# Graph-attention stack: mask built on the Vector engine before the transpose, softmax row scaling moved to the Vector engine, fourth adjacency tile prefetched one iteration earlier

A Trainium2 kernel in raw Bass, reviewed for correctness before it was run.

## The reference

~~~python
import numpy as np
import jax
import jax.numpy as jnp
def _softmax(x, axis=-1):
    return jax.nn.softmax(x, axis=axis)
def _gelu(x):
    return jax.nn.gelu(x, approximate=True)
def _silu(x):
    return jax.nn.silu(x)
def _sigmoid(x):
    return jax.nn.sigmoid(x)
def _layernorm(x, axis=-1, eps=1e-05):
    m = jnp.mean(x, axis=axis, keepdims=True)
    v = jnp.var(x, axis=axis, keepdims=True)
    return (x - m) / jnp.sqrt(v + eps)
def _scatter_add(tgt, idx, src, axis=0):
    return tgt.at[idx].add(src)
def _segment_sum(src, seg, n):
    return jax.ops.segment_sum(src, seg, n)
kernel_name = 'mk_adj_preln_d4_adj_r2_f6c5da'
def setup_inputs(seed: int=0):
    np.random.seed(seed)
    _w = jnp.asarray
    def _rec_inputs():
        import jax
        import jax.numpy as jnp
        _gk = jax.random.key(seed)
        x = -0.0005146 + 1 * jax.random.normal(jax.random.fold_in(_gk, 1), (8, 1024, 128), jnp.float32)
        _w = (1.0 + jnp.arange(1024, dtype=jnp.float32)) ** (-0.5)
        _w = _w / _w.mean()
        _pij = jnp.clip(0.015625 * _w[:, None] * _w[None, :], 0.0, 1.0)
        _a = jax.random.uniform(jax.random.fold_in(_gk, 2), (8, 1024, 1024)) < _pij
        adj = _a.astype(jnp.int32)
        return (x, adj)
    x, adj = _rec_inputs()
    def _L0_gnn_setup():
        import jax, jax.numpy as jnp
        import numpy as np
        B, N, C, OUT, S = (4, 1024, 128, 128, 25)
        DENSITY = 0.008
        key = jax.random.key(seed)
        kA, kX, kW = jax.random.split(key, 3)
        A = jax.random.bernoulli(kA, DENSITY, (B, N, N)).astype(jnp.int32)
        X = jax.random.normal(kX, (B, N, C), dtype=jnp.float32)
        W = jax.random.normal(kW, (2 * C, OUT), dtype=jnp.float32) * np.float32(1.0 / np.sqrt(2 * C))
        b = jnp.zeros((OUT,), dtype=jnp.float32)
        return {'A': A, 'X': X, 'W': W, 'b': b}
    _L0_gnn_all = _L0_gnn_setup()
    _L0_gnn_in = {k: v for k, v in _L0_gnn_all.items() if k in ('W', 'b')}
    del _L0_gnn_all
    def _L1_gnn_setup():
        import jax, jax.numpy as jnp
        import numpy as np
        B, N, F_IN, F_OUT = (8, 1024, 128, 128)
        ALPHA = 0.2
        NEG_BIG = -9000000000000000.0
        key = jax.random.key(seed)
        k1, k2, k3, k4 = jax.random.split(key, 4)
        x = jax.random.normal(k1, (B, N, F_IN), dtype=jnp.float32)
        adj = jax.random.randint(k2, (B, N, N), 0, 2, dtype=jnp.int32)
        gain = 1.414
        lim_W = gain * np.sqrt(6.0 / (F_IN + F_OUT))
        W = jax.random.uniform(k3, (F_IN, F_OUT), dtype=jnp.float32, minval=-lim_W, maxval=lim_W)
        lim_a = gain * np.sqrt(6.0 / (2 * F_OUT + 1))
        a = jax.random.uniform(k4, (2 * F_OUT, 1), dtype=jnp.float32, minval=-lim_a, maxval=lim_a)
        return {'x': x, 'adj': adj, 'W': W, 'a': a}
    _L1_gnn_all = _L1_gnn_setup()
    _L1_gnn_in = {k: v for k, v in _L1_gnn_all.items() if k in ('W', 'a')}
    del _L1_gnn_all
    def _L2_gnn_setup():
        import jax, jax.numpy as jnp
        import numpy as np
        NEG_INF = -1000000000.0
        LEAKY_SLOPE = 0.2
        key = jax.random.key(seed)
        k1, k2, k3, k4 = jax.random.split(key, 4)
        B, N, D_in, D_out = (8, 1024, 128, 128)
        x = jax.random.normal(k1, (B, N, D_in), dtype=jnp.float32)
        adj_matrix = jax.random.randint(k2, (B, N, N), 0, 2, dtype=jnp.int32)
        W = jax.random.normal(k3, (D_out, D_in), dtype=jnp.float32) / np.sqrt(D_in)
        a = jax.random.normal(k4, (1, 2 * D_out), dtype=jnp.float32) / np.sqrt(2 * D_out)
        return {'x': x, 'adj_matrix': adj_matrix, 'W': W, 'a': a}
    _L2_gnn_all = _L2_gnn_setup()
    _L2_gnn_in = {k: v for k, v in _L2_gnn_all.items() if k in ('W', 'a')}
    del _L2_gnn_all
    def _L3_gnn_setup():
        import jax, jax.numpy as jnp
        import numpy as np
        BS, N, D, R = (16, 256, 128, 2)
        key = jax.random.key(seed)
        ks = jax.random.split(key, 9)
        s = 1.0 / np.sqrt(D)
        return {'encoded_spans': jax.random.normal(ks[0], (BS, N, D), dtype=jnp.float32), 'w_rel1': jax.random.normal(ks[1], (R, D, D), dtype=jnp.float32) * s, 'w_root1': jax.random.normal(ks[2], (D, D), dtype=jnp.float32) * s, 'b1': jnp.zeros((D,), dtype=jnp.float32), 'w_rel2': jax.random.normal(ks[3], (R, D, D), dtype=jnp.float32) * s, 'w_root2': jax.random.normal(ks[4], (D, D), dtype=jnp.float32) * s, 'b2': jnp.zeros((D,), dtype=jnp.float32), 'aug_adj': jax.random.randint(ks[5], (BS, N, N), 0, 16, dtype=jnp.int64), 'punct_graph': jax.random.randint(ks[6], (BS, N, N), 0, 16, dtype=jnp.int64)}
    _L3_gnn_all = _L3_gnn_setup()
    _L3_gnn_in = {k: v for k, v in _L3_gnn_all.items() if k in ('w_rel1', 'w_root1', 'b1', 'w_rel2', 'w_root2', 'b2')}
    del _L3_gnn_all
    return {'x': x, 'adj': adj, 'L0_gnn_W': _L0_gnn_in['W'], 'L0_gnn_b': _L0_gnn_in['b'], 'L1_gnn_W': _L1_gnn_in['W'], 'L1_gnn_a': _L1_gnn_in['a'], 'L2_gnn_W': _L2_gnn_in['W'], 'L2_gnn_a': _L2_gnn_in['a'], 'L3_gnn_w_rel1': _L3_gnn_in['w_rel1'], 'L3_gnn_w_root1': _L3_gnn_in['w_root1'], 'L3_gnn_b1': _L3_gnn_in['b1'], 'L3_gnn_w_rel2': _L3_gnn_in['w_rel2'], 'L3_gnn_w_root2': _L3_gnn_in['w_root2'], 'L3_gnn_b2': _L3_gnn_in['b2']}
def reference(x, adj, L0_gnn_W, L0_gnn_b, L1_gnn_W, L1_gnn_a, L2_gnn_W, L2_gnn_a, L3_gnn_w_rel1, L3_gnn_w_root1, L3_gnn_b1, L3_gnn_w_rel2, L3_gnn_w_root2, L3_gnn_b2):
    import jax
    import jax.numpy as jnp
    def _L0_gnn_ref(A, X, W, b):
        import jax, jax.numpy as jnp
        import numpy as np
        B, N, C, OUT, S = (4, 1024, 128, 128, 25)
        DENSITY = 0.008
        mask = A != 0
        neg_inf = jnp.float32(-jnp.inf)
        pri = -jnp.arange(N, dtype=jnp.float32)
        scores = jnp.where(mask, pri, neg_inf)
        vals, idx = jax.lax.top_k(scores, S)
        valid = vals > neg_inf
        feats = jax.vmap(lambda x, i: x[i])(X, idx)
        feats = jnp.where(valid[..., None], feats, neg_inf)
        agg = feats.max(axis=2)
        degree = mask.sum(axis=-1)
        agg = jnp.where((degree <= S)[..., None], jnp.maximum(agg, 0.0), agg)
        h = jnp.concatenate([X, agg], axis=-1)
        out = jax.nn.relu(jnp.einsum('bnf,fo->bno', h, W) + b)
        return out
    def _L1_gnn_ref(x, adj, W, a):
        import jax, jax.numpy as jnp
        import numpy as np
        B, N, F_IN, F_OUT = (8, 1024, 128, 128)
        ALPHA = 0.2
        NEG_BIG = -9000000000000000.0
        h = jnp.einsum('bnf,fo->bno', x, W)
        a1 = a[:F_OUT, 0]
        a2 = a[F_OUT:, 0]
        s1 = h @ a1
        s2 = h @ a2
        e = jax.nn.leaky_relu(s1[:, :, None] + s2[:, None, :], negative_slope=ALPHA)
        att = jnp.where(adj > 0, e, jnp.float32(NEG_BIG))
        att = jax.nn.softmax(att, axis=1)
        h_prime = jnp.einsum('bij,bjo->bio', att, h)
        return jax.nn.elu(h_prime)
    def _L2_gnn_ref(x, adj_matrix, W, a):
        import jax, jax.numpy as jnp
        import numpy as np
        NEG_INF = -1000000000.0
        LEAKY_SLOPE = 0.2
        h = jnp.einsum('bnd,od->bno', x, W)
        D = h.shape[-1]
        a_left, a_right = (a[0, :D], a[0, D:])
        e = (h @ a_left)[:, :, None] + (h @ a_right)[:, None, :]
        e = jnp.where(e > 0, e, LEAKY_SLOPE * e)
        e = jnp.where(adj_matrix == 0, NEG_INF, e)
        alpha = jax.nn.softmax(e, axis=-1)
        return jnp.einsum('bij,bjd->bid', alpha, h)
    def _L3_gnn_ref(encoded_spans, w_rel1, w_root1, b1, w_rel2, w_root2, b2, aug_adj, punct_graph):
        import jax, jax.numpy as jnp
        import numpy as np
        BS, N, D, R = (16, 256, 128, 2)
        mask_punct = (punct_graph == 1) & (aug_adj != 1)
        mask_aug = aug_adj == 1
        masks = jnp.stack([mask_punct, mask_aug]).astype(encoded_spans.dtype)
        deg = jnp.maximum(masks.sum(axis=2), 1.0)[..., None]
        def conv(x, w_rel, w_root, b):
            out = jnp.einsum('bnd,de->bne', x, w_root) + b
            for r in range(R):
                agg = jnp.einsum('bij,bid->bjd', masks[r], x) / deg[r]
                out = out + jnp.einsum('bjd,de->bje', agg, w_rel[r])
            return out
        h = jax.nn.elu(conv(encoded_spans, w_rel1, w_root1, b1))
        h = jax.nn.elu(conv(h, w_rel2, w_root2, b2))
        return h
    h = jnp.maximum(_layernorm(x, axis=-1), 0.0)
    x = x + _L0_gnn_ref(adj, h, L0_gnn_W, L0_gnn_b)
    h = jnp.maximum(_layernorm(x, axis=-1), 0.0)
    x = x + _L1_gnn_ref(h, adj, L1_gnn_W, L1_gnn_a)
    h = jnp.maximum(_layernorm(x, axis=-1), 0.0)
    x = x + _L2_gnn_ref(h, adj, L2_gnn_W, L2_gnn_a)
    h = jnp.maximum(_layernorm(x, axis=-1), 0.0)
    x = x + _L3_gnn_ref(h, L3_gnn_w_rel1, L3_gnn_w_root1, L3_gnn_b1, L3_gnn_w_rel2, L3_gnn_w_root2, L3_gnn_b2, adj, adj)
    return x
_drawn_inputs = setup_inputs
def setup_inputs(seed=0):
    import zlib
    import numpy as np
    out = dict(_drawn_inputs(seed))
    spreads = {'L0_gnn_b': (0.0, 0.1), 'L3_gnn_b1': (0.0, 0.1), 'L3_gnn_b2': (0.0, 0.1)}
    factors = {'L2_gnn_a': 2.867}
    for name, (base, spread) in spreads.items():
        noise = np.random.default_rng([zlib.crc32(name.encode()), seed]).standard_normal(out[name].shape)
        drawn = base * np.exp(spread * noise) if base else spread * noise
        out[name] = jnp.asarray(drawn.astype(out[name].dtype))
    for name, factor in factors.items():
        out[name] = (out[name] * factor).astype(out[name].dtype)
    return out
~~~

## The kernel before

This version passed the check below.

~~~python
from contextlib import ExitStack
import concourse.bass as bass
from concourse import mybir
ALU = mybir.AluOpType
ACT = mybir.ActivationFunctionType
AX_X = mybir.AxisListType.X
F32 = mybir.dt.float32
F16 = mybir.dt.float16
BF16 = mybir.dt.bfloat16
I32 = mybir.dt.int32
U32 = mybir.dt.uint32
P = 128
EPS = 1e-5
SLOPE = 0.2
BIG = 9e15
SAMPLES = 25
GSLOTS = 3
HALF = 512
ROOT_SEED = 1597463007.0
def gnn_stack(nc, x, adj, L0_gnn_W, L0_gnn_b, L1_gnn_W, L1_gnn_a, L2_gnn_W, L2_gnn_a,
              L3_gnn_w_rel1, L3_gnn_w_root1, L3_gnn_b1, L3_gnn_w_rel2, L3_gnn_w_root2, L3_gnn_b2, out):
    B, N, C = x.shape
    T = N // P
    ROUNDS = -(-SAMPLES // 8)
    assert C == P and T == 8
    with ExitStack() as ctx:
        def sb(name, shape, dt):
            return ctx.enter_context(nc.sbuf_tensor(name, shape, dt))
        def sem(name):
            return ctx.enter_context(nc.semaphore(name))
        h0_rows = [nc.dram_tensor(f"h0_rows{q}", [N + 1, C], F32, kind="Internal").ap() for q in range(2)]
        ident = sb("ident", [P, P], F32)
        ident_bf = sb("ident_bf", [P, P], BF16)
        ones = sb("ones", [P, P], F32)
        ones_bf = sb("ones_bf", [P, P], BF16)
        big = sb("big", [P, 1], F32)
        zero_row = sb("zero_row", [1, C], F32)
        countdown = sb("countdown", [P, N], F16)
        w0 = sb("w0", [P, 2, C], F32)
        b0_row = sb("b0_row", [1, HALF], F32)
        w1 = sb("w1", [P, C], F32)
        w2 = sb("w2", [P, C], F32)
        w1T = sb("w1T", [P, C], F32)
        w2T = sb("w2T", [P, C], F32)
        att_cols = sb("att_cols", [P, 4], F32)
        att_wide = sb("att_wide", [P, 4, P], F32)
        score_w = sb("score_w", [P, 4, P], F32)
        conv_w = sb("conv_w", [P, 4, C], F32)
        conv_b = sb("conv_b", [P, 2], F32)
        xs = [sb(f"xs{q}", [P, T, C], F32) for q in range(2)]
        kinds = [sb(f"kinds{q}", [P, T, N], BF16) for q in range(2)]
        h0 = [sb(f"h0_{q}", [P, T, C], F32) for q in range(2)]
        agg = sb("agg", [P, T, C], F32)
        raw = sb("raw", [P, 2, N], I32)
        key = sb("key", [P, N], F16)
        top = sb("top", [P, 8 * ROUNDS], F16)
        idx = sb("idx", [P, T, 8 * ROUNDS], U32)
        gath = sb("gath", [P, GSLOTS, SAMPLES * C], F32)
        mask = sb("mask", [P, T, N], BF16)
        maskT = sb("maskT", [P, T, N], BF16)
        hn = sb("hn", [P, T, C], F32)
        hT = sb("hT", [P, N], F32)
        aggT = sb("aggT", [P, N], F32)
        gn = sb("gn", [P, T, C], F32)
        rowneg = sb("rowneg", [P, N], F32)
        rowneg02 = sb("rowneg02", [P, N], F32)
        colneg = sb("colneg", [P, T], F32)
        tmp = sb("tmp", [P, N], F32)
        score = sb("score", [P, 2, N], F32)
        prob = sb("prob", [P, 2, N], F32)
        probT = sb("probT", [P, 2, N], F32)
        negmax = sb("negmax", [P, T], F32)
        total = sb("total", [P, T], F32)
        rtotal = sb("rtotal", [P, T], F32)
        gz = sb("gz", [P, 2, C], F32)
        parts = score[:, :, :].bitcast(BF16).rearrange("p a n -> p (a n)")[:, 0:3 * N].rearrange("p (a n) -> p a n", a=3)
        ideg = probT[:, 0, :]
        pos = probT[:, 1, :]
        rest = prob[:, 0, :]
        ebuf = prob[:, 1, :]
        hcT = sb("hcT", [P, N], F32)
        stats = sb("stats", [P, T, 6], F32)
        mv = sb("mv", [P, T, 2], F32)
        var = sb("var", [P, T], F32)
        root = sb("root", [P, 2, T], F32)
        shift = sb("shift", [P, 2, T], F32)
        conv_negb = sb("conv_negb", [P, 2], F32)
        half = sb("half", [P, T], F32)
        sq = sb("sq", [P, T], F32)
        psA, psB, psC, psD = [ctx.enter_context(nc.psum_tensor(n, [P, N], F32)) for n in ("psA", "psB", "psC", "psD")]
        psDb = psD[:, :].bitcast(BF16).rearrange("p (h t i) -> p h t i", h=2, t=T)
        consts_ready = sem("consts_ready")
        weights_in = sem("weights_in")
        wT_ps = sem("wT_ps")
        wT_sb = sem("wT_sb")
        att_wide_ready = sem("att_wide_ready")
        score_w_ps = sem("score_w_ps")
        score_w_sb = sem("score_w_sb")
        zero_stored = sem("zero_stored")
        sp_turn = sem("sp_turn")
        pool_turn = sem("pool_turn")
        x_in = sem("x_in")
        adj_in = [sem(f"adj_in{i}") for i in range(2)]
        raw_used = sem("raw_used")
        kinds_sb = sem("kinds_sb")
        x0_in = sem("x0_in")
        norm0_ready = sem("norm0_ready")
        norm_ready = sem("norm_ready")
        h0_ready = sem("h0_ready")
        h0_stored = sem("h0_stored")
        idx_ready = sem("idx_ready")
        gathered = [sem(f"gathered{i}") for i in range(GSLOTS)]
        reduced = sem("reduced")
        h0T_ps = sem("h0T_ps")
        aggT_ps = sem("aggT_ps")
        hT_sb = sem("hT_sb")
        aggT_sb = sem("aggT_sb")
        lin0_ps = sem("lin0_ps")
        mask_ready = sem("mask_ready")
        maskT_ps = sem("maskT_ps")
        kindsT_sb = sem("kindsT_sb")
        maskT_sb = sem("maskT_sb")
        hn_ready = sem("hn_ready")
        hnT_ps = sem("hnT_ps")
        scores_ps = sem("scores_ps")
        scores_sb = sem("scores_sb")
        proj_ps = sem("proj_ps")
        proj_sb = sem("proj_sb")
        score_ready = sem("score_ready")
        prob_sb = sem("prob_sb")
        rtotal_ready = sem("rtotal_ready")
        gz_ready = sem("gz_ready")
        pv_done = sem("pv_done")
        att1_ps = sem("att1_ps")
        elu_arg = sem("elu_arg")
        elu_sb = sem("elu_sb")
        probT_ps = sem("probT_ps")
        probT_sb = sem("probT_sb")
        ctx_done = sem("ctx_done")
        part_sb = sem("part_sb")
        rest_ready = sem("rest_ready")
        deg_ps = sem("deg_ps")
        neigh_ps = sem("neigh_ps")
        neighT_sb = sem("neighT_sb")
        conv_ps = sem("conv_ps")
        hc_ready = sem("hc_ready")
        hc_ps = sem("hc_ps")
        x_final = sem("x_final")
        out_stored = sem("out_stored")
        dve_step = sem("dve_step")
        x_v = x.rearrange("b (t p) c -> b p t c", p=P)
        out_v = out.rearrange("b (t p) c -> b p t c", p=P)
        adj_v = adj.rearrange("b (t p) j -> b t p j", p=P)
        WEIGHT_DMAS = 16
        block = ctx.enter_context(nc.Block())
        @block.sync
        def _(sp):
            def load_x0(g, q):
                sp.dma_start(h0[q][:, :, :], x_v[g]).then_inc(x0_in, 16)
            def load_x(g, q):
                sp.dma_start(xs[q][:, :, :], x_v[g]).then_inc(x_in, 16)
            def store_h0(g, q):
                sp.wait_ge(h0_ready, g + 1)
                sp.sem_inc(sp_turn, 1)
                sp.dma_start(h0_rows[q][0:N].rearrange("(t p) c -> p t c", p=P), h0[q][:, :, :]).then_inc(h0_stored, 16)
            def load_adj(g, t, first=False):
                if not first:
                    sp.wait_ge(raw_used, 8 * g + t - 1)
                    sp.sem_inc(sp_turn, 1)
                    sp.wait_ge(kinds_sb, 8 * g + t - 1)
                    sp.sem_inc(sp_turn, 1)
                sp.dma_start(raw[:, t % 2, :], adj_v[g, t]).then_inc(adj_in[t % 2], 16)
            load_x0(0, 0)
            load_adj(0, 0, first=True)
            load_adj(0, 1, first=True)
            sp.wait_ge(consts_ready, 1)
            for q in range(2):
                sp.dma_start(h0_rows[q][N:N + 1, :], zero_row[0:1, :]).then_inc(zero_stored, 16)
            store_h0(0, 0)
            load_adj(0, 2)
            for dst, src in (
                (w0[:, 0, :], L0_gnn_W[0:C]), (w0[:, 1, :], L0_gnn_W[C:2 * C]),
                (w1[:, :], L1_gnn_W), (w2[:, :], L2_gnn_W),
                (att_cols[:, 0:1], L1_gnn_a[0:C]), (att_cols[:, 1:2], L1_gnn_a[C:2 * C]),
                (att_cols[:, 2:3], L2_gnn_a[:, C:2 * C].rearrange("a o -> o a")),
                (att_cols[:, 3:4], L2_gnn_a[:, 0:C].rearrange("a o -> o a")),
                (conv_w[:, 0, :], L3_gnn_w_root1), (conv_w[:, 1, :], L3_gnn_w_rel1[1]),
                (conv_w[:, 2, :], L3_gnn_w_root2), (conv_w[:, 3, :], L3_gnn_w_rel2[1]),
                (conv_b[:, 0:1], L3_gnn_b1.rearrange("(o a) -> o a", a=1)),
                (conv_b[:, 1:2], L3_gnn_b2.rearrange("(o a) -> o a", a=1)),
            ):
                sp.dma_start(dst, src).then_inc(weights_in, 16)
            for r in range(HALF // C):
                sp.dma_start(b0_row[0:1, r * C:(r + 1) * C], L0_gnn_b.rearrange("(a o) -> a o", a=1)).then_inc(weights_in, 16)
            load_x(0, 0)
            for t in range(3, T):
                load_adj(0, t)
            load_x0(1, 1)
            load_adj(1, 0)
            store_h0(1, 1)
            load_adj(1, 1)
            load_adj(1, 2)
            load_x(1, 1)
            def iteration(g, q, ahead=2):
                if ahead >= 2:
                    sp.wait_ge(h0T_ps, g + 1)
                    sp.sem_inc(sp_turn, 1)
                    load_x0(g + 2, q)
                if ahead >= 1:
                    for t in range(3, T):
                        load_adj(g + 1, t)
                if ahead >= 2:
                    load_adj(g + 2, 0)
                    sp.wait_ge(reduced, 8 * g + 8)
                    sp.sem_inc(sp_turn, 1)
                    store_h0(g + 2, q)
                    load_adj(g + 2, 1)
                    load_adj(g + 2, 2)
                sp.wait_ge(x_final, g + 1)
                sp.sem_inc(sp_turn, 1)
                sp.dma_start(out_v[g], xs[q][:, :, :]).then_inc(out_stored, 16)
                if ahead >= 2:
                    sp.wait_ge(out_stored, 16 * g + 16)
                    sp.sem_inc(sp_turn, 1)
                    load_x(g + 2, q)
            with sp.Fori(0, (B - 2) // 2) as pair:
                for q in range(2):
                    iteration(pair * 2 + q, q)
            iteration(B - 2, 0, ahead=1)
            iteration(B - 1, 1, ahead=0)
            sp.wait_ge(out_stored, 16 * B)
        @block.gpsimd
        def _(pool):
            nc.gpsimd.memset(zero_row[:, :], 0.0)
            nc.gpsimd.memset(ones[:, :], 1.0)
            nc.gpsimd.memset(big[:, :], BIG)
            nc.gpsimd.memset(ones_bf[:, :], 1.0)
            nc.gpsimd.iota(countdown[:, :], pattern=[[-1, N]], base=N, channel_multiplier=0,
                           allow_small_or_imprecise_dtypes=True)
            nc.gpsimd.memset(ident[:, :], 0.0).then_inc(consts_ready, 1)
            pool.wait_ge(consts_ready, 1)
            nc.gpsimd.affine_select(out=ident[:, :], in_=ident[:, :], compare_op=ALU.not_equal, fill=1.0, base=0,
                                    pattern=[[-1, P]], channel_multiplier=1).then_inc(consts_ready, 1)
            pool.wait_ge(consts_ready, 2)
            nc.gpsimd.tensor_copy(ident_bf[:, :], ident[:, :]).then_inc(consts_ready, 1)
            pool.wait_ge(zero_stored, 32)
            def gather(g, q, first=False):
                pool.wait_ge(h0_stored, 16 * g + 16)
                for t in range(T):
                    pool.wait_ge(idx_ready, 8 * g + t + 1)
                    if not (first and t < GSLOTS):
                        pool.wait_ge(reduced, 8 * g + (-1, 0, -2, 1, 2, 3, 4, 5)[t])
                    pool.sem_inc(pool_turn, 1)
                    for s in range(SAMPLES):
                        nc.gpsimd.indirect_dma_start(
                            out=gath[:, t % GSLOTS, s * C:(s + 1) * C], out_offset=None, in_=h0_rows[q][:, :],
                            in_offset=bass.IndirectOffsetOnAxis(ap=idx[:, t, s:s + 1], axis=0),
                        ).then_inc(gathered[t % GSLOTS], 16)
            gather(0, 0, first=True)
            with pool.Fori(0, (B - 2) // 2) as pair:
                gather(pair * 2 + 1, 1)
                gather(pair * 2 + 2, 0)
            gather(B - 1, 1)
        @block.scalar
        def _(act):
            def projections(g, layer):
                act.wait_ge(hnT_ps, 3 * g + 1 + layer)
                nc.scalar.activation(hT[:, :], psB[:, :], ACT.Relu).then_inc(hT_sb, 1)
                act.wait_ge(scores_ps, 2 * g + 1 + layer)
                nc.scalar.mul(colneg[:, :], psD[:, 0:T], SLOPE - 1.0)
                nc.scalar.mul(rowneg[:, :], psC[:, :], -1.0)
                nc.scalar.mul(rowneg02[:, :], psC[:, :], -SLOPE).then_inc(scores_sb, 1)
                act.wait_ge(proj_ps, 2 * g + 1 + layer)
                nc.scalar.copy(gn[:, :, :].rearrange("p t c -> p (t c)"), psA[:, :]).then_inc(proj_sb, 1)
            def softmax(g, layer, t):
                n = 8 * layer + t
                act.wait_ge(score_ready, 16 * g + n + 1)
                if layer == 0 and t >= 2:
                    act.wait_ge(pv_done, 8 * g + t - 1)
                if layer == 1 and t >= 2:
                    act.wait_ge(probT_ps, 8 * g + t - 1)
                nc.scalar.activation(prob[:, t % 2, :], score[:, t % 2, :], ACT.Exp, bias=negmax[:, t:t + 1],
                                     scale=-1.0, accum_out=total[:, t:t + 1]).then_inc(prob_sb, 1)
            def scale_rows(g, t):
                act.wait_ge(rtotal_ready, 8 * g + t + 1)
                if t >= 2:
                    act.wait_ge(pv_done, 8 * g + t - 1)
                nc.scalar.mul(gz[:, t % 2, :], gn[:, t, :], rtotal[:, t:t + 1]).then_inc(gz_ready, 1)
            def move_probT(g, t):
                act.wait_ge(probT_ps, 8 * g + t + 1)
                if t >= 2:
                    act.wait_ge(ctx_done, 8 * g + t - 1)
                nc.scalar.copy(probT[:, t % 2, :], (psB, psC)[t % 2][:, :]).then_inc(probT_sb, 1)
            def copy_kinds(g, q, t):
                act.wait_ge(adj_in[t % 2], 16 * (4 * g + t // 2 + 1))
                nc.scalar.copy(kinds[q][:, t, :], raw[:, t % 2, :]).then_inc(kinds_sb, 1)
            def normalise(src, dst, which, func):
                for t in range(T):
                    last = nc.scalar.activation(dst[:, t, :], src[:, t, :], func, bias=shift[:, which, t:t + 1],
                                                scale=root[:, which, t:t + 1])
                return last
            def normalise0(g, q):
                act.wait_ge(norm0_ready, g + 1)
                normalise(h0[q], h0[q], 1, ACT.Relu).then_inc(h0_ready, 1)
            def normalise_x(g, q, layer):
                act.wait_ge(norm_ready, 3 * g + layer)
                normalise(xs[q], hn, 0, ACT.Relu if layer == 3 else ACT.Identity).then_inc(hn_ready, 1)
            def elu(g, n):
                src = psC if n == 0 else psD
                act.wait_ge(att1_ps if n == 0 else conv_ps, g + 1 if n == 0 else 2 * g + n)
                nc.scalar.activation(ebuf, src[:, :], ACT.Relu, scale=-1.0,
                                     bias=0.0 if n == 0 else conv_negb[:, n - 1:n]).then_inc(elu_arg, 1)
                if n > 0:
                    nc.scalar.activation(pos, src[:, :], ACT.Relu, bias=conv_b[:, n - 1:n])
                act.wait_ge(elu_arg, 3 * g + n + 1)
                nc.scalar.activation(ebuf, ebuf, ACT.Exp, scale=-1.0).then_inc(elu_sb, 1)
            def split(g, n, src):
                nc.scalar.copy(parts[:, 0, :], src).then_inc(part_sb, 1)
                for k in range(1, 3):
                    act.wait_ge(rest_ready, 4 * g + 2 * n + k)
                    nc.scalar.copy(parts[:, k, :], (rest, tmp[:, :])[k - 1]).then_inc(part_sb, 1)
            def iteration(g, q, ahead=2):
                o = 1 - q
                act.wait_ge(h0T_ps, g + 1)
                nc.scalar.copy(hT[:, :], psB[:, :]).then_inc(hT_sb, 1)
                act.wait_ge(aggT_ps, g + 1)
                nc.scalar.copy(aggT[:, :], psC[:, :]).then_inc(aggT_sb, 1)
                if ahead >= 1:
                    copy_kinds(g + 1, o, 3)
                for t in range(T):
                    act.wait_ge(maskT_ps, 8 * g + t + 1)
                    nc.scalar.activation(maskT[:, :, t * P:(t + 1) * P], psDb[:, t % 2], ACT.Relu).then_inc(kindsT_sb, 1)
                act.wait_ge(kindsT_sb, 8 * g + T)
                nc.scalar.activation(maskT[:, :, :].rearrange("p t i -> p (t i)"), maskT[:, :, :].rearrange("p t i -> p (t i)"),
                                     ACT.Relu, scale=-BIG, bias=big[:, 0:1]).then_inc(maskT_sb, 1)
                normalise_x(g, q, 1)
                if ahead >= 1:
                    copy_kinds(g + 1, o, 4)
                projections(g, 0)
                for t in range(T):
                    softmax(g, 0, t)
                    if t >= 1:
                        scale_rows(g, t - 1)
                scale_rows(g, T - 1)
                if ahead >= 1:
                    copy_kinds(g + 1, o, 5)
                act.wait_ge(pv_done, 8 * g + T)
                nc.scalar.copy(hT[:, :], psB[:, :]).then_inc(hT_sb, 1)
                elu(g, 0)
                normalise_x(g, q, 2)
                if ahead >= 1:
                    copy_kinds(g + 1, o, 6)
                projections(g, 1)
                for t in range(T):
                    softmax(g, 1, t)
                    if t >= 1:
                        move_probT(g, t - 1)
                move_probT(g, T - 1)
                if ahead >= 1:
                    copy_kinds(g + 1, o, 7)
                normalise_x(g, q, 3)
                act.wait_ge(hn_ready, 3 * g + 3)
                split(g, 0, hn[:, :, :].rearrange("p t c -> p (t c)"))
                act.wait_ge(hnT_ps, 3 * g + 3)
                nc.scalar.copy(hT[:, :], psB[:, :]).then_inc(hT_sb, 1)
                if ahead >= 2:
                    normalise0(g + 2, q)
                    act.wait_ge(mask_ready, 2 * g + 2)
                    copy_kinds(g + 2, q, 0)
                elu(g, 1)
                act.wait_ge(hc_ps, 2 * g + 1)
                split(g, 1, psB[:, :])
                if ahead >= 2:
                    copy_kinds(g + 2, q, 1)
                    copy_kinds(g + 2, q, 2)
                elu(g, 2)
            copy_kinds(0, 0, 0)
            normalise0(0, 0)
            for t in range(1, T):
                copy_kinds(0, 0, t)
            act.wait_ge(wT_ps, 1)
            nc.scalar.copy(w1T[:, :], psA[:, 0:P])
            nc.scalar.copy(w2T[:, :], psA[:, P:2 * P]).then_inc(wT_sb, 1)
            act.wait_ge(score_w_ps, 1)
            nc.scalar.copy(score_w[:, :, :].rearrange("p a c -> p (a c)"), psB[:, 0:HALF]).then_inc(score_w_sb, 1)
            nc.scalar.mul(conv_negb[:, :], conv_b[:, :], -1.0)
            normalise0(1, 1)
            for t in range(3):
                copy_kinds(1, 1, t)
            with act.Fori(0, (B - 2) // 2) as pair:
                for q in range(2):
                    iteration(pair * 2 + q, q)
            iteration(B - 2, 0, ahead=1)
            iteration(B - 1, 1, ahead=0)
        @block.vector
        def _(dve):
            chain = {"n": 0}
            def link(ins):
                chain["n"] += 1
                ins.then_inc(dve_step, 1)
                dve.wait_ge(dve_step, chain["n"])
            def restart_links():
                dve.sem_clear(dve_step)
                chain["n"] = 0
            V = nc.vector
            def flat(a):
                return a.rearrange("p t c -> p (t c)")
            def moments(src, which):
                y, m = root[:, which, :], shift[:, which, :]
                for t in range(T):
                    last = V.bn_stats(stats[:, t, :], src[:, t, :])
                link(last)
                for t in range(T):
                    last = V.bn_aggr(mv[:, t, :], stats[:, t, :])
                link(last)
                link(V.tensor_scalar(var[:, :], mv[:, :, 1], EPS, None, ALU.add))
                V.tensor_scalar(y.bitcast(I32), var[:, :].bitcast(I32), -0.5, ROOT_SEED, ALU.mult, ALU.add)
                link(V.tensor_scalar(half[:, :], var[:, :], -0.5, None, ALU.mult))
                for _ in range(3):
                    link(V.tensor_tensor(sq[:, :], y, y, ALU.mult))
                    link(V.tensor_tensor(sq[:, :], sq[:, :], half[:, :], ALU.mult))
                    link(V.scalar_tensor_tensor(out=y, in0=sq[:, :], scalar=1.5, in1=y, op0=ALU.add, op1=ALU.mult))
                return V.scalar_tensor_tensor(out=m, in0=mv[:, :, 0], scalar=-1.0, in1=y, op0=ALU.mult, op1=ALU.mult)
            def select(g, t):
                dve.wait_ge(adj_in[t % 2], 16 * (4 * g + t // 2 + 1))
                link(V.scalar_tensor_tensor(out=key[:, :], in0=raw[:, t % 2, :], scalar=0.0, in1=countdown[:, :],
                                            op0=ALU.not_equal, op1=ALU.mult))
                for r in range(ROUNDS):
                    link(V.max(top[:, 8 * r:8 * r + 8], key[:, :]))
                    if r == 0:
                        dve.sem_inc(raw_used, 1)
                    if r < ROUNDS - 1:
                        link(V.match_replace(key[:, :], top[:, 8 * r:8 * r + 8], key[:, :], 0.0))
                V.tensor_scalar(idx[:, t, :], top[:, :], -1.0, float(N), ALU.mult, ALU.add).then_inc(idx_ready, 1)
            def reduce(g, t):
                slot = t % GSLOTS
                dve.wait_ge(gathered[slot], 16 * SAMPLES * ((3, 3, 2)[slot] * g + t // GSLOTS + 1))
                V.tensor_reduce(out=agg[:, t, :], in_=gath[:, slot, :].rearrange("p (s c) -> p c s", c=C),
                                axis=AX_X, op=ALU.max).then_inc(reduced, 1)
            def head(g, q):
                dve.wait_ge(x0_in, 16 * g + 16)
                moments(h0[q], 1).then_inc(norm0_ready, 1)
            def scores(g, layer, t):
                n = 8 * layer + t
                if n >= 2:
                    dve.wait_ge(prob_sb, 16 * g + n - 1)
                leaky = (tmp, hcT)[t % 2][:, :]
                link(V.scalar_tensor_tensor(out=leaky, in0=rowneg[:, :], scalar=colneg[:, t:t + 1],
                                            in1=rowneg02[:, :], op0=ALU.add, op1=ALU.min))
                V.tensor_tensor_reduce(out=score[:, t % 2, :], in0=leaky, in1=(maskT, mask)[layer][:, t, :],
                                       scale=1.0, scalar=3e38, op0=ALU.add, op1=ALU.min,
                                       accum_out=negmax[:, t:t + 1]).then_inc(score_ready, 1)
            def invert_sums(g, t):
                dve.wait_ge(prob_sb, 16 * g + t + 1)
                V.reciprocal(rtotal[:, t:t + 1], total[:, t:t + 1]).then_inc(rtotal_ready, 1)
            def split(g, n, src):
                dve.wait_ge(part_sb, 6 * g + 3 * n + 1)
                V.tensor_tensor(rest, src, parts[:, 0, :], ALU.subtract).then_inc(rest_ready, 1)
                dve.wait_ge(part_sb, 6 * g + 3 * n + 2)
                V.tensor_tensor(tmp[:, :], rest, parts[:, 1, :], ALU.subtract).then_inc(rest_ready, 1)
            def divide(g, n):
                dve.wait_ge(neigh_ps, 2 * g + n + 1)
                V.tensor_tensor(aggT[:, :], psA[:, :], ideg, ALU.mult).then_inc(neighT_sb, 1)
            def elu(g, n):
                dve.wait_ge(elu_sb, 3 * g + n + 2)
                V.scalar_tensor_tensor(out=hcT[:, :], in0=ebuf, scalar=-1.0, in1=pos,
                                       op0=ALU.add, op1=ALU.add).then_inc(hc_ready, 1)
            def iteration(g, q, ahead=2):
                X = flat(xs[q][:, :, :])
                restart_links()
                if ahead >= 1:
                    select(g + 1, 3)
                dve.wait_ge(x_in, 16 * g + 16)
                dve.wait_ge(lin0_ps, g + 1)
                link(V.scalar_tensor_tensor(out=X, in0=psA[:, :], scalar=0.0, in1=X, op0=ALU.max, op1=ALU.add))
                moments(xs[q], 0).then_inc(norm_ready, 1)
                if ahead >= 1:
                    reduce(g + 1, 0)
                    select(g + 1, 4)
                dve.wait_ge(maskT_sb, g + 1)
                dve.wait_ge(scores_sb, 2 * g + 1)
                for t in range(T):
                    scores(g, 0, t)
                    if t >= 1:
                        invert_sums(g, t - 1)
                invert_sums(g, T - 1)
                if ahead >= 1:
                    reduce(g + 1, 1)
                    select(g + 1, 5)
                    reduce(g + 1, 2)
                dve.wait_ge(elu_arg, 3 * g + 1)
                link(V.scalar_tensor_tensor(out=X, in0=psC[:, :], scalar=0.0, in1=X, op0=ALU.max, op1=ALU.add))
                dve.wait_ge(elu_sb, 3 * g + 1)
                link(V.scalar_tensor_tensor(out=X, in0=ebuf, scalar=-1.0, in1=X, op0=ALU.add, op1=ALU.add))
                moments(xs[q], 0).then_inc(norm_ready, 1)
                V.tensor_scalar(flat(mask[:, :, :]), flat(kinds[q][:, :, :]), 0.0, BIG, ALU.is_equal, ALU.mult).then_inc(mask_ready, 1)
                if ahead >= 1:
                    select(g + 1, 6)
                    reduce(g + 1, 3)
                dve.wait_ge(mask_ready, 2 * g + 1)
                dve.wait_ge(scores_sb, 2 * g + 2)
                for t in range(T):
                    scores(g, 1, t)
                if ahead >= 1:
                    select(g + 1, 7)
                    reduce(g + 1, 4)
                dve.wait_ge(prob_sb, 16 * g + 16)
                link(V.reciprocal(rtotal[:, :], total[:, :]))
                dve.wait_ge(ctx_done, 8 * g + T)
                for t in range(T):
                    last = V.scalar_tensor_tensor(out=xs[q][:, t, :], in0=psA[:, t * P:(t + 1) * P],
                                                  scalar=rtotal[:, t:t + 1], in1=xs[q][:, t, :], op0=ALU.mult, op1=ALU.add)
                link(last)
                moments(xs[q], 0).then_inc(norm_ready, 1)
                V.tensor_scalar(flat(mask[:, :, :]), flat(kinds[q][:, :, :]), 1.0, None, ALU.is_equal).then_inc(mask_ready, 1)
                if ahead >= 2:
                    head(g + 2, q)
                split(g, 0, flat(hn[:, :, :]))
                dve.wait_ge(deg_ps, g + 1)
                link(V.tensor_scalar(ideg, psC[:, :], 1.0, None, ALU.max))
                link(V.reciprocal(ideg, ideg))
                if ahead >= 1:
                    reduce(g + 1, 5)
                    reduce(g + 1, 6)
                divide(g, 0)
                if ahead >= 2:
                    select(g + 2, 0)
                elu(g, 0)
                dve.wait_ge(hc_ps, 2 * g + 1)
                split(g, 1, psB[:, :])
                if ahead >= 2:
                    select(g + 2, 1)
                divide(g, 1)
                if ahead >= 2:
                    select(g + 2, 2)
                elu(g, 1)
                dve.wait_ge(hc_ps, 2 * g + 2)
                V.tensor_tensor(X, psB[:, :], X, ALU.add).then_inc(x_final, 1)
                if ahead >= 1:
                    reduce(g + 1, 7)
            dve.wait_ge(consts_ready, 3)
            head(0, 0)
            select(0, 0)
            select(0, 1)
            dve.wait_ge(weights_in, 16 * 18)
            for a in range(4):
                last = V.tensor_scalar(att_wide[:, a, :], ones[:, :], att_cols[:, a:a + 1], None, ALU.mult)
            last.then_inc(att_wide_ready, 1)
            for t in range(2, T):
                select(0, t)
                if t >= 3:
                    reduce(0, t - 3)
            head(1, 1)
            select(1, 0)
            reduce(0, 5)
            select(1, 1)
            reduce(0, 6)
            select(1, 2)
            reduce(0, 7)
            with dve.Fori(0, (B - 2) // 2) as pair:
                for q in range(2):
                    iteration(pair * 2 + q, q)
            iteration(B - 2, 0, ahead=1)
            iteration(B - 1, 1, ahead=0)
        @block.tensor
        def _(pe):
            def transposes(dst, src, identity):
                for t in range(T):
                    last = nc.tensor.transpose(dst[:, t * P:(t + 1) * P], src[:, t * P:(t + 1) * P], identity)
                return last
            def flat(a):
                return a.rearrange("p t c -> p (t c)")
            pe.wait_ge(weights_in, 16 * 18)
            pe.wait_ge(consts_ready, 3)
            nc.tensor.transpose(psA[:, 0:P], w1[:, :], ident[:, :])
            nc.tensor.transpose(psA[:, P:2 * P], w2[:, :], ident[:, :]).then_inc(wT_ps, 1)
            pe.wait_ge(wT_sb, 1)
            pe.wait_ge(att_wide_ready, 1)
            nc.tensor.matmul(psB[:, 0:2 * P], w1T[:, :], flat(att_wide[:, 0:2, :]), start=True, stop=True)
            nc.tensor.matmul(psB[:, 2 * P:4 * P], w2[:, :], flat(att_wide[:, 2:4, :]), start=True, stop=True).then_inc(score_w_ps, 1)
            pe.wait_ge(score_w_sb, 1)
            def project(g, layer):
                weight = (w1, w2T)[layer]
                pe.wait_ge(hn_ready, 3 * g + 1 + layer)
                transposes(psB, flat(hn[:, :, :]), ident[:, :]).then_inc(hnT_ps, 1)
                pe.wait_ge(hT_sb, 5 * g + (2, 4)[layer])
                for t in range(T):
                    nc.tensor.matmul(psD[:, t:t + 1], hT[:, t * P:(t + 1) * P], score_w[:, 2 * layer + 1, 0:1], start=True, stop=True)
                for h in range(N // HALF):
                    last = nc.tensor.matmul(psC[:, h * HALF:(h + 1) * HALF], score_w[:, 2 * layer, :],
                                            hT[:, h * HALF:(h + 1) * HALF], start=True, stop=True)
                last.then_inc(scores_ps, 1)
                for t in range(T):
                    last = nc.tensor.matmul(psA[:, t * P:(t + 1) * P], hT[:, t * P:(t + 1) * P], weight[:, :], start=True, stop=True)
                last.then_inc(proj_ps, 1)
            def conv(g, n):
                pe.wait_ge(part_sb, 6 * g + 3 * n + 3)
                for h in range(N // HALF):
                    for k in range(3):
                        for t in range(T):
                            last = nc.tensor.matmul(psA[:, h * HALF:(h + 1) * HALF], parts[:, k, t * P:(t + 1) * P],
                                                    mask[:, t, h * HALF:(h + 1) * HALF],
                                                    start=(k == 0 and t == 0), stop=(k == 2 and t == T - 1))
                last.then_inc(neigh_ps, 1)
                rootT = (hT, hcT)[n]
                pe.wait_ge(neighT_sb, 2 * g + n + 1)
                if n == 0:
                    pe.wait_ge(hT_sb, 5 * g + 5)
                for h in range(N // HALF):
                    cols = slice(h * HALF, (h + 1) * HALF)
                    nc.tensor.matmul(psD[:, cols], conv_w[:, 2 * n, :], rootT[:, cols], start=True, stop=False)
                    last = nc.tensor.matmul(psD[:, cols], conv_w[:, 2 * n + 1, :], aggT[:, cols], start=False, stop=True)
                last.then_inc(conv_ps, 1)
                pe.wait_ge(hc_ready, 2 * g + n + 1)
                transposes(psB, hcT, ident[:, :]).then_inc(hc_ps, 1)
            def attend(g, t):
                pe.wait_ge(probT_sb, 8 * g + t + 1)
                for j in range(T):
                    last = nc.tensor.matmul(psA[:, t * P:(t + 1) * P], probT[:, t % 2, j * P:(j + 1) * P], gn[:, j, :],
                                            start=(j == 0), stop=(j == T - 1))
                last.then_inc(ctx_done, 1)
            def iteration(g, q):
                pe.wait_ge(h0_ready, g + 1)
                pe.wait_ge(kinds_sb, 8 * g + T)
                pe.wait_ge(reduced, 8 * g + T)
                transposes(psB, flat(h0[q][:, :, :]), ident[:, :]).then_inc(h0T_ps, 1)
                transposes(psC, flat(agg[:, :, :]), ident[:, :]).then_inc(aggT_ps, 1)
                pe.wait_ge(hT_sb, 5 * g + 1)
                pe.wait_ge(aggT_sb, g + 1)
                for h in range(N // HALF):
                    nc.tensor.matmul(psA[:, h * HALF:(h + 1) * HALF], ones[0:1, :], b0_row[0:1, :], start=True, stop=False,
                                     skip_group_check=True)
                    for t in range(h * T // 2, (h + 1) * T // 2):
                        rows = slice(t * P, (t + 1) * P)
                        nc.tensor.matmul(psA[:, rows], hT[:, rows], w0[:, 0, :], start=False, stop=False, skip_group_check=True)
                        last = nc.tensor.matmul(psA[:, rows], aggT[:, rows], w0[:, 1, :], start=False, stop=True, skip_group_check=True)
                last.then_inc(lin0_ps, 1)
                for t in range(T):
                    if t >= 2:
                        pe.wait_ge(kindsT_sb, 8 * g + t - 1)
                    for j in range(T):
                        last = nc.tensor.transpose(psDb[:, t % 2, j], kinds[q][:, t, j * P:(j + 1) * P], ident_bf[:, :])
                    last.then_inc(maskT_ps, 1)
                pe.wait_ge(kindsT_sb, 8 * g + T)
                project(g, 0)
                for t in range(T):
                    pe.wait_ge(prob_sb, 16 * g + t + 1)
                    pe.wait_ge(gz_ready, 8 * g + t + 1)
                    for h in range(N // HALF):
                        cols = slice(h * HALF, (h + 1) * HALF)
                        last = nc.tensor.matmul(psB[:, cols], gz[:, t % 2, :], prob[:, t % 2, cols], start=(t == 0), stop=(t == T - 1))
                    last.then_inc(pv_done, 1)
                pe.wait_ge(hT_sb, 5 * g + 3)
                transposes(psC, hT, ident[:, :]).then_inc(att1_ps, 1)
                project(g, 1)
                pe.wait_ge(proj_sb, 2 * g + 2)
                for t in range(T):
                    pe.wait_ge(prob_sb, 16 * g + 8 + t + 1)
                    if t >= 2:
                        pe.wait_ge(probT_sb, 8 * g + t - 1)
                    transposes((psB, psC)[t % 2], prob[:, t % 2, :], ident[:, :]).then_inc(probT_ps, 1)
                    if t >= 1:
                        attend(g, t - 1)
                attend(g, T - 1)
                pe.wait_ge(hn_ready, 3 * g + 3)
                transposes(psB, flat(hn[:, :, :]), ident[:, :]).then_inc(hnT_ps, 1)
                pe.wait_ge(mask_ready, 2 * g + 2)
                for h in range(N // HALF):
                    for t in range(T):
                        last = nc.tensor.matmul(psC[:, h * HALF:(h + 1) * HALF], ones_bf[:, :], mask[:, t, h * HALF:(h + 1) * HALF],
                                                start=(t == 0), stop=(t == T - 1))
                last.then_inc(deg_ps, 1)
                conv(g, 0)
                conv(g, 1)
            with pe.Fori(0, (B - 2) // 2) as pair:
                for q in range(2):
                    iteration(pair * 2 + q, q)
            iteration(B - 2, 0)
            iteration(B - 1, 1)
_INS = ['x', 'adj', 'L0_gnn_W', 'L0_gnn_b', 'L1_gnn_W', 'L1_gnn_a', 'L2_gnn_W', 'L2_gnn_a', 'L3_gnn_w_rel1',
        'L3_gnn_w_root1', 'L3_gnn_b1', 'L3_gnn_w_rel2', 'L3_gnn_w_root2', 'L3_gnn_b2']
_OUTS = [((8, 1024, 128), 'float32')]
def kernel(**inputs):
    import numpy as _np
    import concourse.bacc as _bacc
    from concourse import mybir as _mybir
    from concourse.bass_utils import run_bass_kernel_spmd as _run
    nc = _bacc.Bacc("TRN2", target_bir_lowering=False, num_devices=1)
    arrays, args = {}, []
    for name in _INS:
        a = _np.ascontiguousarray(inputs[name])
        arrays[f"in_{name}_dram"] = a
        args.append(nc.dram_tensor(f"in_{name}_dram", a.shape, _mybir.dt.from_np(a.dtype), kind="ExternalInput").ap())
    for i, (shape, dtype) in enumerate(_OUTS):
        dt = _mybir.dt.from_np(_np.dtype(dtype))
        args.append(nc.dram_tensor(f"out_{i}_dram", shape, dt, kind="ExternalOutput").ap())
    gnn_stack(nc, *args)
    r = _run(nc, [arrays], core_ids=[0])
    return r.results[0]["out_0_dram"]
~~~

## The change

The change takes work off the Scalar engine. The additive mask (0 or 9e15) is now computed from `kinds` in one Vector instruction at the top of each iteration. The Tensor engine transposes that finished mask, so the Scalar engine only copies it out of PSUM and the large in-place Relu disappears. The reciprocal and the scaling of `gn` into `gz` become back-to-back Vector work without a cross-engine handshake, and adjacency tile 3 of the next graph is loaded one iteration earlier so that the first `select` does not stall.

~~~diff
--- before.py
+++ after.py
@@ -32,9 +32,8 @@
         ident = sb("ident", [P, P], F32)
         ident_bf = sb("ident_bf", [P, P], BF16)
         ones = sb("ones", [P, P], F32)
         ones_bf = sb("ones_bf", [P, P], BF16)
-        big = sb("big", [P, 1], F32)
         zero_row = sb("zero_row", [1, C], F32)
         countdown = sb("countdown", [P, N], F16)
         w0 = sb("w0", [P, 2, C], F32)
         b0_row = sb("b0_row", [1, HALF], F32)
@@ -117,9 +116,8 @@
         aggT_sb = sem("aggT_sb")
         lin0_ps = sem("lin0_ps")
         mask_ready = sem("mask_ready")
         maskT_ps = sem("maskT_ps")
-        kindsT_sb = sem("kindsT_sb")
         maskT_sb = sem("maskT_sb")
         hn_ready = sem("hn_ready")
         hnT_ps = sem("hnT_ps")
         scores_ps = sem("scores_ps")
@@ -127,9 +125,8 @@
         proj_ps = sem("proj_ps")
         proj_sb = sem("proj_sb")
         score_ready = sem("score_ready")
         prob_sb = sem("prob_sb")
-        rtotal_ready = sem("rtotal_ready")
         gz_ready = sem("gz_ready")
         pv_done = sem("pv_done")
         att1_ps = sem("att1_ps")
         elu_arg = sem("elu_arg")
@@ -199,24 +196,26 @@
             load_adj(1, 0)
             store_h0(1, 1)
             load_adj(1, 1)
             load_adj(1, 2)
+            load_adj(1, 3)
             load_x(1, 1)
             def iteration(g, q, ahead=2):
                 if ahead >= 2:
                     sp.wait_ge(h0T_ps, g + 1)
                     sp.sem_inc(sp_turn, 1)
                     load_x0(g + 2, q)
                 if ahead >= 1:
-                    for t in range(3, T):
+                    for t in range(4, T):
                         load_adj(g + 1, t)
                 if ahead >= 2:
                     load_adj(g + 2, 0)
                     sp.wait_ge(reduced, 8 * g + 8)
                     sp.sem_inc(sp_turn, 1)
                     store_h0(g + 2, q)
                     load_adj(g + 2, 1)
                     load_adj(g + 2, 2)
+                    load_adj(g + 2, 3)
                 sp.wait_ge(x_final, g + 1)
                 sp.sem_inc(sp_turn, 1)
                 sp.dma_start(out_v[g], xs[q][:, :, :]).then_inc(out_stored, 16)
                 if ahead >= 2:
@@ -232,9 +231,8 @@
         @block.gpsimd
         def _(pool):
             nc.gpsimd.memset(zero_row[:, :], 0.0)
             nc.gpsimd.memset(ones[:, :], 1.0)
-            nc.gpsimd.memset(big[:, :], BIG)
             nc.gpsimd.memset(ones_bf[:, :], 1.0)
             nc.gpsimd.iota(countdown[:, :], pattern=[[-1, N]], base=N, channel_multiplier=0,
                            allow_small_or_imprecise_dtypes=True)
             nc.gpsimd.memset(ident[:, :], 0.0).then_inc(consts_ready, 1)
@@ -280,13 +278,8 @@
                 if layer == 1 and t >= 2:
                     act.wait_ge(probT_ps, 8 * g + t - 1)
                 nc.scalar.activation(prob[:, t % 2, :], score[:, t % 2, :], ACT.Exp, bias=negmax[:, t:t + 1],
                                      scale=-1.0, accum_out=total[:, t:t + 1]).then_inc(prob_sb, 1)
-            def scale_rows(g, t):
-                act.wait_ge(rtotal_ready, 8 * g + t + 1)
-                if t >= 2:
-                    act.wait_ge(pv_done, 8 * g + t - 1)
-                nc.scalar.mul(gz[:, t % 2, :], gn[:, t, :], rtotal[:, t:t + 1]).then_inc(gz_ready, 1)
             def move_probT(g, t):
                 act.wait_ge(probT_ps, 8 * g + t + 1)
                 if t >= 2:
                     act.wait_ge(ctx_done, 8 * g + t - 1)
@@ -328,21 +321,15 @@
                 if ahead >= 1:
                     copy_kinds(g + 1, o, 3)
                 for t in range(T):
                     act.wait_ge(maskT_ps, 8 * g + t + 1)
-                    nc.scalar.activation(maskT[:, :, t * P:(t + 1) * P], psDb[:, t % 2], ACT.Relu).then_inc(kindsT_sb, 1)
-                act.wait_ge(kindsT_sb, 8 * g + T)
-                nc.scalar.activation(maskT[:, :, :].rearrange("p t i -> p (t i)"), maskT[:, :, :].rearrange("p t i -> p (t i)"),
-                                     ACT.Relu, scale=-BIG, bias=big[:, 0:1]).then_inc(maskT_sb, 1)
+                    nc.scalar.copy(maskT[:, :, t * P:(t + 1) * P], psDb[:, t % 2]).then_inc(maskT_sb, 1)
                 normalise_x(g, q, 1)
                 if ahead >= 1:
                     copy_kinds(g + 1, o, 4)
                 projections(g, 0)
                 for t in range(T):
                     softmax(g, 0, t)
-                    if t >= 1:
-                        scale_rows(g, t - 1)
-                scale_rows(g, T - 1)
                 if ahead >= 1:
                     copy_kinds(g + 1, o, 5)
                 act.wait_ge(pv_done, 8 * g + T)
                 nc.scalar.copy(hT[:, :], psB[:, :]).then_inc(hT_sb, 1)
@@ -364,9 +351,9 @@
                 act.wait_ge(hnT_ps, 3 * g + 3)
                 nc.scalar.copy(hT[:, :], psB[:, :]).then_inc(hT_sb, 1)
                 if ahead >= 2:
                     normalise0(g + 2, q)
-                    act.wait_ge(mask_ready, 2 * g + 2)
+                    act.wait_ge(mask_ready, 3 * g + 3)
                     copy_kinds(g + 2, q, 0)
                 elu(g, 1)
                 act.wait_ge(hc_ps, 2 * g + 1)
                 split(g, 1, psB[:, :])
@@ -449,11 +436,16 @@
                                             in1=rowneg02[:, :], op0=ALU.add, op1=ALU.min))
                 V.tensor_tensor_reduce(out=score[:, t % 2, :], in0=leaky, in1=(maskT, mask)[layer][:, t, :],
                                        scale=1.0, scalar=3e38, op0=ALU.add, op1=ALU.min,
                                        accum_out=negmax[:, t:t + 1]).then_inc(score_ready, 1)
-            def invert_sums(g, t):
+            def scale_rows(g, t):
                 dve.wait_ge(prob_sb, 16 * g + t + 1)
-                V.reciprocal(rtotal[:, t:t + 1], total[:, t:t + 1]).then_inc(rtotal_ready, 1)
+                link(V.reciprocal(rtotal[:, t:t + 1], total[:, t:t + 1]))
+                if t >= 2:
+                    dve.wait_ge(pv_done, 8 * g + t - 1)
+                if t == 0:
+                    dve.wait_ge(proj_sb, 2 * g + 1)
+                V.tensor_scalar(gz[:, t % 2, :], gn[:, t, :], rtotal[:, t:t + 1], None, ALU.mult).then_inc(gz_ready, 1)
             def split(g, n, src):
                 dve.wait_ge(part_sb, 6 * g + 3 * n + 1)
                 V.tensor_tensor(rest, src, parts[:, 0, :], ALU.subtract).then_inc(rest_ready, 1)
                 dve.wait_ge(part_sb, 6 * g + 3 * n + 2)
@@ -467,8 +459,9 @@
                                        op0=ALU.add, op1=ALU.add).then_inc(hc_ready, 1)
             def iteration(g, q, ahead=2):
                 X = flat(xs[q][:, :, :])
                 restart_links()
+                V.tensor_scalar(flat(mask[:, :, :]), flat(kinds[q][:, :, :]), 0.0, BIG, ALU.is_le, ALU.mult).then_inc(mask_ready, 1)
                 if ahead >= 1:
                     select(g + 1, 3)
                 dve.wait_ge(x_in, 16 * g + 16)
                 dve.wait_ge(lin0_ps, g + 1)
@@ -476,15 +469,15 @@
                 moments(xs[q], 0).then_inc(norm_ready, 1)
                 if ahead >= 1:
                     reduce(g + 1, 0)
                     select(g + 1, 4)
-                dve.wait_ge(maskT_sb, g + 1)
+                dve.wait_ge(maskT_sb, 8 * g + T)
                 dve.wait_ge(scores_sb, 2 * g + 1)
                 for t in range(T):
                     scores(g, 0, t)
                     if t >= 1:
-                        invert_sums(g, t - 1)
-                invert_sums(g, T - 1)
+                        scale_rows(g, t - 1)
+                scale_rows(g, T - 1)
                 if ahead >= 1:
                     reduce(g + 1, 1)
                     select(g + 1, 5)
                     reduce(g + 1, 2)
@@ -496,9 +489,9 @@
                 V.tensor_scalar(flat(mask[:, :, :]), flat(kinds[q][:, :, :]), 0.0, BIG, ALU.is_equal, ALU.mult).then_inc(mask_ready, 1)
                 if ahead >= 1:
                     select(g + 1, 6)
                     reduce(g + 1, 3)
-                dve.wait_ge(mask_ready, 2 * g + 1)
+                dve.wait_ge(mask_ready, 3 * g + 2)
                 dve.wait_ge(scores_sb, 2 * g + 2)
                 for t in range(T):
                     scores(g, 1, t)
                 if ahead >= 1:
@@ -620,9 +613,8 @@
                                             start=(j == 0), stop=(j == T - 1))
                 last.then_inc(ctx_done, 1)
             def iteration(g, q):
                 pe.wait_ge(h0_ready, g + 1)
-                pe.wait_ge(kinds_sb, 8 * g + T)
                 pe.wait_ge(reduced, 8 * g + T)
                 transposes(psB, flat(h0[q][:, :, :]), ident[:, :]).then_inc(h0T_ps, 1)
                 transposes(psC, flat(agg[:, :, :]), ident[:, :]).then_inc(aggT_ps, 1)
                 pe.wait_ge(hT_sb, 5 * g + 1)
@@ -634,15 +626,16 @@
                         rows = slice(t * P, (t + 1) * P)
                         nc.tensor.matmul(psA[:, rows], hT[:, rows], w0[:, 0, :], start=False, stop=False, skip_group_check=True)
                         last = nc.tensor.matmul(psA[:, rows], aggT[:, rows], w0[:, 1, :], start=False, stop=True, skip_group_check=True)
                 last.then_inc(lin0_ps, 1)
+                pe.wait_ge(mask_ready, 3 * g + 1)
                 for t in range(T):
                     if t >= 2:
-                        pe.wait_ge(kindsT_sb, 8 * g + t - 1)
+                        pe.wait_ge(maskT_sb, 8 * g + t - 1)
                     for j in range(T):
-                        last = nc.tensor.transpose(psDb[:, t % 2, j], kinds[q][:, t, j * P:(j + 1) * P], ident_bf[:, :])
+                        last = nc.tensor.transpose(psDb[:, t % 2, j], mask[:, t, j * P:(j + 1) * P], ident_bf[:, :])
                     last.then_inc(maskT_ps, 1)
-                pe.wait_ge(kindsT_sb, 8 * g + T)
+                pe.wait_ge(maskT_sb, 8 * g + T)
                 project(g, 0)
                 for t in range(T):
                     pe.wait_ge(prob_sb, 16 * g + t + 1)
                     pe.wait_ge(gz_ready, 8 * g + t + 1)
@@ -663,9 +656,9 @@
                         attend(g, t - 1)
                 attend(g, T - 1)
                 pe.wait_ge(hn_ready, 3 * g + 3)
                 transposes(psB, flat(hn[:, :, :]), ident[:, :]).then_inc(hnT_ps, 1)
-                pe.wait_ge(mask_ready, 2 * g + 2)
+                pe.wait_ge(mask_ready, 3 * g + 3)
                 for h in range(N // HALF):
                     for t in range(T):
                         last = nc.tensor.matmul(psC[:, h * HALF:(h + 1) * HALF], ones_bf[:, :], mask[:, t, h * HALF:(h + 1) * HALF],
                                                 start=(t == 0), stop=(t == T - 1))
~~~

## The check

The check is the build for the chip, then a run in the instruction-level simulator with its race detector on. The run must end, and the outputs must be finite and agree with the reference within bounds. The ways it can end:

A. it passes
B. a data race: two accesses to the same memory (SBUF, PSUM or DRAM) that nothing orders, a PSUM bank conflict among them
C. a semaphore race: a wait that different increments can meet, or an increment or clear that is not ordered with a wait and can change what the wait sees
D. deadlock or hang: instructions wait on each other for ever, whether the build finds the cycle, the simulator stops, or the run times out
E. NaN or inf turns up in an output or on the way
F. wrong values: finite, but they differ from the reference by more than the check allows
G. a read of memory that was never written or still holds another tile's data, or an access out of bounds
H. the build refuses the kernel: no space, an operand or instruction that the hardware rules do not allow, or a check of the builder such as low-precision accumulation
I. the chip stops the program with an error

## The review, before the run

**`kinds` into the new mask.** This place deserves the least trust. `V.tensor_scalar(flat(mask...), flat(kinds[q]...), 0.0, BIG, ALU.is_le, ALU.mult)` opens the Vector iteration with no wait on `kinds_sb`, and the Tensor engine's `pe.wait_ge(kinds_sb, 8 * g + T)` is gone. The order must therefore be indirect.
- For g ≥ 1, tiles 0..2 are copied in Scalar iteration g-2 (the prologue for g = 1) and tiles 3..7 in g-1. All come before Scalar's last `elu(g-1, 2)`. Vector's `elu(g-1, 1)` waits `elu_sb` ≥ 3(g-1)+3, which is that increment. Covered.
- For g = 0, `load_adj(1, 1)` waits `kinds_sb` ≥ 8, meaning all eight copies of graph 0. Vector's prologue `select(1, 1)` waits `adj_in[1]` ≥ 16·5 = 80, which that DMA completes. Covered through SP and the DMA.

**`mask`, now written three times per iteration.**
- Write 1 of g against the `conv(g-1, 1)` reads: Vector has waited `hc_ps` ≥ 2(g-1)+2, issued after those matmuls.
- Write 2 against the transposes: Vector has waited `maskT_sb` ≥ 8g+8, and those copies follow the transposes.
- Write 3 follows the layer-1 `scores` on the same engine, with links between, as before.
- Counts: `mask_ready` reaches 3g+1, 3g+2 and 3g+3. The waits are PE 3g+1 (transposes), Vector 3g+2 (layer 1), PE 3g+3 (degree) and Scalar 3g+3 (reuse of `kinds[q]`). All match.

**psD and `maskT`.** For t ≥ 2 the Tensor engine waits `maskT_sb` ≥ 8g+t-1, which is the copy of t-2 out of the same bank. `project(g, 0)` waits 8g+8 before writing psD. The previous psD reader, Scalar's `elu(g-1, 2)`, precedes `hT_sb` 5g+1. Vector waits 8g+T before `scores`. The previous reads of `maskT` ended before Scalar's previous layer-0 softmaxes.

**`scale_rows` on Vector.**
- `link(V.reciprocal(...))` orders `rtotal` before its use as a scalar operand.
- The wait on `prob_sb` ≥ 16g+t+1 covers `total`, and `proj_sb` ≥ 2g+1 covers `gn`.
- The `gz` slot is guarded by `pv_done` ≥ 8g+t-1, which is matmul t-2.
- The layer-1 rewrite of `gn` by Scalar follows `pv_done` 8g+8, hence all eight `gz_ready`, so the Vector reads are finished.

**Cycle check.** At step t Vector issues `scores(t)` and then `scale_rows(t-1)`. The latter needs softmax t-1 and product t-3. Softmax t needs product t-2, whose `gz` was issued at step t-1. No cycle.

**Prefetch.** `load_adj(g + 2, 3)` waits `raw_used` and `kinds_sb` ≥ 8(g+2)+2. These come from `select(g+2, 1)` and `copy_kinds(g+2, q, 1)`, both in iteration g and before `x_final`. Both readers of slot 1 have then passed their `adj_in` wait, so one DMA at a time uses the semaphore. In the prologue `load_adj(1, 3)` needs 10 of each, supplied by `select(1, 1)` and `copy_kinds(1, 1, 1)`. The range `range(4, T)` continues without a gap. Tile 3 of graph B-1 is loaded in iteration B-3.

**Removed PE wait.** The psB transposes at the top of an iteration still follow Vector's final read, because `reduced` ≥ 8g+8 includes `reduce(g, 7)`, issued after the `x_final` add. psC's last reader is also an earlier Vector instruction.

**Leftovers.** No use of `big`, `kindsT_sb` or `rtotal_ready` remains.

**Numerics.** 9e15 rounds to 2^53 in bf16, as in the old Relu output. A transpose against a bf16 identity is exact. `is_le` 0 matches the reference's `adj > 0`. The shapes `[P, 8, 128]` agree on both sides of the copy. Vector does the same fp32 multiply that Scalar did.

Chances: A 0.89, B 0.04, C 0.015, D 0.02, E 0.005, F 0.015, G 0.005, H 0.01, I 0.00.

Forecast: A

## The result

The version passed the check.

## Why

The version passed the build, the simulator and its race detector. The run gives only the verdict; the reasons below are read from the code.

**The mask write without a `kinds` wait.** `V.tensor_scalar(flat(mask...), flat(kinds[q]...), 0.0, BIG, ALU.is_le, ALU.mult)` reads all eight tiles, and no `kinds_sb` wait stands before it.
- For g ≥ 1, the Scalar copies of graph g all precede `elu(g-1, 2)` in that engine's program. Vector's `elu(g-1, 1)` waits `elu_sb` ≥ 3(g-1)+3, which is the increment of that call.
- For g = 0, `load_adj(1, 1)` waits `kinds_sb` ≥ 8, and Vector's prologue `select(1, 1)` waits `adj_in[1]` ≥ 80, which that load completes.

Moving a `copy_kinds(g + 1, o, 7)` behind `elu(g, 2)` would have removed this cover and left a race on `kinds` (not run).

**Three writes of `mask` per graph.** `mask_ready` now reaches 3g+1, 3g+2 and 3g+3, and every wait was renumbered. Had the degree matmuls kept `2 * g + 2`, the value at g = 0 would be 2. That is met by the second write, while the third is still to come, so the Tensor engine could read the 9e15 mask. At g = 2 the old value 6 would be met before the graph starts (not run).

**`maskT_sb`, now one increment per tile.** Vector waits `8 * g + T` before the layer-0 scores. The old `g + 1` would be met at g = 0 after one of eight copies, and only the `scores_sb` wait on the next line would still cover the other seven (not run). The Tensor engine's `8 * g + t - 1` frees the psD bank used by tile t-2. `8 * g + T` frees psD for `project(g, 0)`.

**`gz` and `gn` on Vector.**
- `link(V.reciprocal(...))` holds the multiply until `rtotal` is written. Without it, the scalar operand would be read with nothing ordering it.
- `proj_sb` ≥ 2g+1 orders Scalar's copy into `gn` before Vector's read; before, both were on Scalar, with `prob_sb` and `rtotal_ready` between them.
- For t ≥ 2, `pv_done` ≥ 8g+t-1 frees the `gz` slot.
- For t = 0 and 1, the slots were last read by products 6 and 7 of the graph before. Vector passed `elu_arg` ≥ 3(g-1)+1 in that graph, and `att1_ps` and all its products lie behind that increment.

**Prefetch.** `load_adj(g + 2, 3)` needs 8(g+2)+2 of `raw_used` and of `kinds_sb`. Vector and Scalar both supply these in iteration g, before `x_final`. The first range became `range(4, T)`. Leaving it at 3 would load tile 3 twice and put `adj_in[1]` a further 16 ahead of its waits with each such graph (not run).

**No wait cycle over the softmax.** Vector's step t issues `scores(t)` and then `scale_rows(t-1)`. Softmax t needs product t-2, whose `gz` was issued at step t-1.

**Numerics.** For integer kinds, `is_le` 0 marks the same entries as the old pair of Relus. The value 9e15 rounds to 2^53 in bf16, and the bf16 transpose carries it uncast.

The evidence does not settle how close any of these orders comes in time, or whether the kernel became faster.

## On a chip

The pass does not show real timing on a chip, where several of these orders run through other engines and a DMA. The Trainium skill's PSUM page says a 2-byte transpose writes pairs as one word and that each element lands at its own address for unit step, even runs and 4-byte alignment; the 128-column blocks of `psDb` fit that. Nothing shown is a run of this kernel on a chip.

## The review in hindsight

The forecast was right. The deciding step was the search for what replaces the dropped `pe.wait_ge(kinds_sb, 8 * g + T)`. The review found it for later graphs through `elu_sb` ≥ 3(g-1)+3, and separately for g = 0 through `load_adj(1, 1)` and `adj_in[1]` ≥ 80. The first trip has no earlier iteration to lean on, so it needed its own chain.

One real gap remains in the argument. "The `gz` slot is guarded by `pv_done` ≥ 8g+t-1, which is matmul t-2" holds only for t ≥ 2, because the code has `if t >= 2:`. Slots 0 and 1 are written again in the next graph without that wait, and the review did not say what orders them. One line that does is `dve.wait_ge(elu_arg, 3 * g + 1)` in the preceding graph.

## What to carry to other kernels

When a change drops a wait, look for the chain that still orders the two accesses, and do it separately for the first trip, where the loop's own history is missing. When a semaphore gains or loses an increment per trip, renumber every wait on it and test each at trips 0, 1 and 2, since an old count may be right at none of them. When work moves to another engine, list which accesses the old engine's instruction order and waits used to cover, and find the semaphore that now covers each. The first uses of a rotating slot, which a `t >= 2` test skips, belong on that list.
